# When the near/far offset count is taken on the tensor engine and decided on the vector engine within the deformable-sampling loop

A Trainium2 kernel in raw Bass, reviewed for correctness before it was run.

## The reference

~~~python
import numpy as np
import jax
import jax.numpy as jnp
def _softmax(x, axis=-1):
    return jax.nn.softmax(x, axis=axis)
def _gelu(x):
    return jax.nn.gelu(x, approximate=True)
def _silu(x):
    return jax.nn.silu(x)
def _sigmoid(x):
    return jax.nn.sigmoid(x)
def _layernorm(x, axis=-1, eps=1e-05):
    m = jnp.mean(x, axis=axis, keepdims=True)
    v = jnp.var(x, axis=axis, keepdims=True)
    return (x - m) / jnp.sqrt(v + eps)
def _scatter_add(tgt, idx, src, axis=0):
    return tgt.at[idx].add(src)
def _segment_sum(src, seg, n):
    return jax.ops.segment_sum(src, seg, n)
kernel_name = 'mk_conv_attn_hybrid_d2_conv_nchw128_r4_524494'
def setup_inputs(seed: int=0):
    np.random.seed(seed)
    _w = jnp.asarray
    def _rec_inputs():
        import jax
        import jax.numpy as jnp
        _gk = jax.random.key(seed)
        x = -0.0002928 + 1 * jax.random.normal(jax.random.fold_in(_gk, 1), (8, 32, 16, 16), jnp.float32)
        return x
    x = _rec_inputs()
    def _L0_conv_setup():
        import jax, jax.numpy as jnp
        from jax import lax
        import numpy as np
        K = 3
        STRIDE = 1
        PAD = 1
        DIL = 1
        def _deform_conv(x, w_off, b_off, w_dcn):
            B, C, H, W = x.shape
            Ho = (H + 2 * PAD - DIL * (K - 1) - 1) // STRIDE + 1
            Wo = (W + 2 * PAD - DIL * (K - 1) - 1) // STRIDE + 1
            KK = K * K
            offset = lax.conv_general_dilated(x, w_off, window_strides=(STRIDE, STRIDE), padding=[(PAD, PAD), (PAD, PAD)], rhs_dilation=(DIL, DIL), dimension_numbers=('NCHW', 'OIHW', 'NCHW'))
            offset = offset + b_off[None, :, None, None]
            off = offset.reshape(B, KK, 2, Ho, Wo)
            dy, dx = (off[:, :, 0], off[:, :, 1])
            ky, kx = jnp.meshgrid(jnp.arange(K), jnp.arange(K), indexing='ij')
            ky = (ky.reshape(-1) * DIL).astype(x.dtype)
            kx = (kx.reshape(-1) * DIL).astype(x.dtype)
            base_y = (jnp.arange(Ho) * STRIDE - PAD).astype(x.dtype)[None, :, None] + ky[:, None, None]
            base_x = (jnp.arange(Wo) * STRIDE - PAD).astype(x.dtype)[None, None, :] + kx[:, None, None]
            y = base_y[None] + dy
            xc = base_x[None] + dx
            y0 = jnp.floor(y)
            x0 = jnp.floor(xc)
            wy = y - y0
            wx = xc - x0
            y0i = y0.astype(jnp.int32)
            x0i = x0.astype(jnp.int32)
            def sample_one(xb, y0i, x0i, wy, wx):
                xf = xb.reshape(C, H * W)
                def corner(iy, ix):
                    valid = (iy >= 0) & (iy < H) & (ix >= 0) & (ix < W)
                    idx = jnp.clip(iy, 0, H - 1) * W + jnp.clip(ix, 0, W - 1)
                    v = jnp.take(xf, idx.reshape(-1), axis=1).reshape(C, KK, Ho, Wo)
                    return v * valid[None].astype(xb.dtype)
                v00 = corner(y0i, x0i)
                v01 = corner(y0i, x0i + 1)
                v10 = corner(y0i + 1, x0i)
                v11 = corner(y0i + 1, x0i + 1)
                return v00 * (1 - wy) * (1 - wx) + v01 * (1 - wy) * wx + v10 * wy * (1 - wx) + v11 * wy * wx
            sampled = jax.vmap(sample_one)(x, y0i, x0i, wy, wx)
            w = w_dcn.reshape(w_dcn.shape[0], C, KK)
            return jnp.einsum('bckhw,ock->bohw', sampled, w)
        key = jax.random.key(seed)
        k1, k2, k3, k4 = jax.random.split(key, 4)
        B, C, H, W, Co = (8, 32, 16, 16, 32)
        x = jax.random.normal(k1, (B, C, H, W), jnp.float32)
        w_off = jax.random.normal(k2, (2 * K * K, C, K, K), jnp.float32) * 0.01
        b_off = jax.random.normal(k3, (2 * K * K,), jnp.float32) * 0.01
        w_dcn = jax.random.normal(k4, (Co, C, K, K), jnp.float32) * (1.0 / np.sqrt(C * K * K))
        return {'x': x, 'w_off': w_off, 'b_off': b_off, 'w_dcn': w_dcn}
    _L0_conv_all = _L0_conv_setup()
    _L0_conv_in = {k: v for k, v in _L0_conv_all.items() if k in ('w_off', 'b_off', 'w_dcn')}
    del _L0_conv_all
    def _L1_attn_setup():
        import jax, jax.numpy as jnp
        import numpy as np
        B, N, D = (8, 512, 32)
        N_LAYER, N_HEAD = (4, 8)
        PARAMS_STD = 0.05
        def _attention(V, Q, Z):
            n = Z.shape[1]
            Attn = jnp.einsum('bni,ij,bmj->bnm', Z, Q, Z)
            values = jnp.einsum('ij,bnj->bni', V, Z)
            return jnp.einsum('bnm,bmi->bni', Attn, values) / n
        key = jax.random.key(seed)
        kz, kv, kq = jax.random.split(key, 3)
        Z = jax.random.normal(kz, (B, N, D), dtype=jnp.float32)
        v_matrix = PARAMS_STD * jax.random.normal(kv, (N_LAYER, N_HEAD, 1, D, D), dtype=jnp.float32)
        q_matrix = PARAMS_STD * jax.random.normal(kq, (N_LAYER, N_HEAD, 1, D, D), dtype=jnp.float32)
        return {'Z': Z, 'v_matrix': v_matrix, 'q_matrix': q_matrix}
    _L1_attn_all = _L1_attn_setup()
    _L1_attn_in = {k: v for k, v in _L1_attn_all.items() if k in ('v_matrix', 'q_matrix')}
    del _L1_attn_all
    def _L1_ffn_setup():
        import jax, jax.numpy as jnp
        import numpy as np
        B, S, D, E, H, O, K = (128, 512, 32, 16, 128, 32, 8)
        key = jax.random.key(seed)
        k0, k1, k2, k3 = jax.random.split(key, 4)
        x = jax.random.normal(k0, (B, S, D), dtype=jnp.float32)
        gate_w = jax.random.normal(k1, (E, D), dtype=jnp.float32) * (1.0 / np.sqrt(D))
        gate_b = jnp.zeros((E,), dtype=jnp.float32)
        weight1 = jax.random.uniform(k2, (E, D + 1, H), dtype=jnp.float32, minval=-1.0, maxval=1.0) * (1.0 / np.sqrt(D + 1))
        weight2 = jax.random.uniform(k3, (E, H + 1, O), dtype=jnp.float32, minval=-1.0, maxval=1.0) * (1.0 / np.sqrt(H + 1))
        return {'x': x, 'gate_w': gate_w, 'gate_b': gate_b, 'weight1': weight1, 'weight2': weight2}
    _L1_ffn_all = _L1_ffn_setup()
    _L1_ffn_in = {k: v for k, v in _L1_ffn_all.items() if k in ('gate_w', 'gate_b', 'weight1', 'weight2')}
    del _L1_ffn_all
    return {'x': x, 'L0_conv_w_off': _L0_conv_in['w_off'], 'L0_conv_b_off': _L0_conv_in['b_off'], 'L0_conv_w_dcn': _L0_conv_in['w_dcn'], 'L1_attn_v_matrix': _L1_attn_in['v_matrix'], 'L1_attn_q_matrix': _L1_attn_in['q_matrix'], 'L1_ffn_gate_w': _L1_ffn_in['gate_w'], 'L1_ffn_gate_b': _L1_ffn_in['gate_b'], 'L1_ffn_weight1': _L1_ffn_in['weight1'], 'L1_ffn_weight2': _L1_ffn_in['weight2']}
def reference(x, L0_conv_w_off, L0_conv_b_off, L0_conv_w_dcn, L1_attn_v_matrix, L1_attn_q_matrix, L1_ffn_gate_w, L1_ffn_gate_b, L1_ffn_weight1, L1_ffn_weight2):
    import jax
    import jax.numpy as jnp
    def _L0_conv_ref(x, w_off, b_off, w_dcn):
        import jax, jax.numpy as jnp
        from jax import lax
        import numpy as np
        K = 3
        STRIDE = 1
        PAD = 1
        DIL = 1
        def _deform_conv(x, w_off, b_off, w_dcn):
            B, C, H, W = x.shape
            Ho = (H + 2 * PAD - DIL * (K - 1) - 1) // STRIDE + 1
            Wo = (W + 2 * PAD - DIL * (K - 1) - 1) // STRIDE + 1
            KK = K * K
            offset = lax.conv_general_dilated(x, w_off, window_strides=(STRIDE, STRIDE), padding=[(PAD, PAD), (PAD, PAD)], rhs_dilation=(DIL, DIL), dimension_numbers=('NCHW', 'OIHW', 'NCHW'))
            offset = offset + b_off[None, :, None, None]
            off = offset.reshape(B, KK, 2, Ho, Wo)
            dy, dx = (off[:, :, 0], off[:, :, 1])
            ky, kx = jnp.meshgrid(jnp.arange(K), jnp.arange(K), indexing='ij')
            ky = (ky.reshape(-1) * DIL).astype(x.dtype)
            kx = (kx.reshape(-1) * DIL).astype(x.dtype)
            base_y = (jnp.arange(Ho) * STRIDE - PAD).astype(x.dtype)[None, :, None] + ky[:, None, None]
            base_x = (jnp.arange(Wo) * STRIDE - PAD).astype(x.dtype)[None, None, :] + kx[:, None, None]
            y = base_y[None] + dy
            xc = base_x[None] + dx
            y0 = jnp.floor(y)
            x0 = jnp.floor(xc)
            wy = y - y0
            wx = xc - x0
            y0i = y0.astype(jnp.int32)
            x0i = x0.astype(jnp.int32)
            def sample_one(xb, y0i, x0i, wy, wx):
                xf = xb.reshape(C, H * W)
                def corner(iy, ix):
                    valid = (iy >= 0) & (iy < H) & (ix >= 0) & (ix < W)
                    idx = jnp.clip(iy, 0, H - 1) * W + jnp.clip(ix, 0, W - 1)
                    v = jnp.take(xf, idx.reshape(-1), axis=1).reshape(C, KK, Ho, Wo)
                    return v * valid[None].astype(xb.dtype)
                v00 = corner(y0i, x0i)
                v01 = corner(y0i, x0i + 1)
                v10 = corner(y0i + 1, x0i)
                v11 = corner(y0i + 1, x0i + 1)
                return v00 * (1 - wy) * (1 - wx) + v01 * (1 - wy) * wx + v10 * wy * (1 - wx) + v11 * wy * wx
            sampled = jax.vmap(sample_one)(x, y0i, x0i, wy, wx)
            w = w_dcn.reshape(w_dcn.shape[0], C, KK)
            return jnp.einsum('bckhw,ock->bohw', sampled, w)
        return _deform_conv(x, w_off, b_off, w_dcn)
    def _L1_attn_ref(Z, v_matrix, q_matrix):
        import jax, jax.numpy as jnp
        import numpy as np
        B, N, D = (8, 512, 32)
        N_LAYER, N_HEAD = (4, 8)
        PARAMS_STD = 0.05
        def _attention(V, Q, Z):
            n = Z.shape[1]
            Attn = jnp.einsum('bni,ij,bmj->bnm', Z, Q, Z)
            values = jnp.einsum('ij,bnj->bni', V, Z)
            return jnp.einsum('bnm,bmi->bni', Attn, values) / n
        n_layer, n_head = (v_matrix.shape[0], v_matrix.shape[1])
        for i in range(n_layer):
            Zi = Z
            residues = jnp.zeros_like(Zi)
            for j in range(n_head):
                Vij = v_matrix[i, j, 0]
                Qij = q_matrix[i, j, 0]
                residues = residues + _attention(Vij, Qij, Zi)
            Z = Zi + residues / n_head
        return Z
    def _L1_ffn_ref(x, gate_w, gate_b, weight1, weight2):
        import jax, jax.numpy as jnp
        import numpy as np
        B, S, D, E, H, O, K = (128, 512, 32, 16, 128, 32, 8)
        Bn, Sn, Dn = x.shape
        logits = jnp.einsum('bsd,ed->bse', x, gate_w) + gate_b
        probs = jax.nn.softmax(logits, axis=1)
        vals, idx = jax.lax.top_k(probs.transpose(0, 2, 1), K)
        topv = vals.transpose(0, 2, 1)
        topi = idx.transpose(0, 2, 1)
        flat_idx = topi.reshape(Bn, K * E)
        gathered = jnp.take_along_axis(x, flat_idx[:, :, None], axis=1)
        gathered = gathered.reshape(Bn, K, E, Dn)
        pooled = jnp.einsum('bked,bke->bed', gathered, topv)
        ones = jnp.ones((E, Bn, 1), dtype=x.dtype)
        h = jnp.concatenate([pooled.transpose(1, 0, 2), ones], axis=-1)
        h = jax.nn.gelu(jnp.einsum('ebd,edh->ebh', h, weight1), approximate=False)
        h = jnp.concatenate([h, ones], axis=-1)
        out = jnp.einsum('ebh,eho->ebo', h, weight2)
        out = out.transpose(1, 0, 2)
        weighted = jnp.einsum('beo,bke->bkeo', out, topv).reshape(Bn, K * E, O)
        outputs = jnp.zeros((Bn, Sn, O), dtype=x.dtype)
        outputs = outputs.at[jnp.arange(Bn)[:, None], flat_idx].add(weighted)
        return outputs
    def _gn(v, G=32, eps=1e-05):
        B_, C_, H_, W_ = v.shape
        g = v.reshape(B_, G, C_ // G, H_, W_)
        m = jnp.mean(g, axis=(2, 3, 4), keepdims=True)
        s = jnp.var(g, axis=(2, 3, 4), keepdims=True)
        return ((g - m) / jnp.sqrt(s + eps)).reshape(v.shape)
    def _ln_c(v, eps=1e-06):
        m = jnp.mean(v, axis=1, keepdims=True)
        s = jnp.var(v, axis=1, keepdims=True)
        return (v - m) / jnp.sqrt(s + eps)
    def _ln_t(v, eps=1e-05):
        m = jnp.mean(v, axis=-1, keepdims=True)
        s = jnp.var(v, axis=-1, keepdims=True)
        return (v - m) / jnp.sqrt(s + eps)
    def _to_tokens(v):
        B_, C_, H_, W_ = v.shape
        return v.reshape(B_, C_, H_ * W_).transpose(0, 2, 1)
    def _from_tokens(t, like):
        B_, C_, H_, W_ = like.shape
        return t.transpose(0, 2, 1).reshape(B_, C_, H_, W_)
    x = x + _L0_conv_ref(_gn(x), L0_conv_w_off, L0_conv_b_off, L0_conv_w_dcn)
    t = _to_tokens(x)
    t = t + _L1_attn_ref(_ln_t(t), L1_attn_v_matrix, L1_attn_q_matrix)
    t = t + _L1_ffn_ref(_ln_t(t), L1_ffn_gate_w, L1_ffn_gate_b, L1_ffn_weight1, L1_ffn_weight2)
    x = _from_tokens(t, x)
    return x
_drawn_inputs = setup_inputs
def setup_inputs(seed=0):
    import zlib
    import numpy as np
    out = dict(_drawn_inputs(seed))
    spreads = {'L1_ffn_gate_b': (0.0, 0.8)}
    factors = {'L0_conv_b_off': 4.851, 'L1_ffn_gate_w': 8.0, 'L1_ffn_weight1': 8.0, 'L1_ffn_weight2': 8.0}
    for name, (base, spread) in spreads.items():
        noise = np.random.default_rng([zlib.crc32(name.encode()), seed]).standard_normal(out[name].shape)
        drawn = base * np.exp(spread * noise) if base else spread * noise
        out[name] = jnp.asarray(drawn.astype(out[name].dtype))
    for name, factor in factors.items():
        out[name] = (out[name] * factor).astype(out[name].dtype)
    return out
~~~

## The kernel before

This version deadlocked:

~~~text
DeadlockException: Deadlock detected!
simulate(): machine quiescent with 14 timeline(s) still parked — deadlock:
  core 0 I-1230: parked on SemWait { wait: SyncWait { sync_type: semaphore, id: 132, ant_name: Some("smp1_done"), wait_mode: sem_ge_imm, wait_value: Some(5), wait_reg: None }, receive_overhead_ns: 12 }
  core 0 I-190: parked on SemWait { wait: SyncWait { sync_type: semaphore, id: 125, ant_name: Some("near_mm"), wait_mode: sem_ge_imm, wait_value: Some(1), wait_reg: None }, receive_overhead_ns: 7 }
  core 0 I-192: parked on DeviceAcquire { device: Engine { engine: DVE, component: WAIT_STAGE }, role: OTHER, parts: DeviceParts { mask: 65535, mode: 0 } }
  core 0 I-194: parked on DeviceAcquire { device: Engine { engine: DVE, component: WAIT_STAGE }, role: OTHER, parts: DeviceParts { mask: 65535, mode: 0 } }
  core 0 I-196: parked on DeviceAcquire { device: Engine { engine: DVE, component: WAIT_STAGE }, role: OTHER, parts: DeviceParts { mask: 65535, mode: 0 } }
  core 0 I-198: parked on DeviceAcquire { device: Engine { engine: DVE, component: WAIT_STAGE }, role: OTHER, parts: DeviceParts { mask: 65535, mode: 0 } }
  core 0 I-200: parked on DeviceAcquire { device: Engine { engine: DVE, component: WAIT_STAGE }, role: OTHER, parts: DeviceParts { mask: 65535, mode: 0 } }
  core 0 I-202: parked on DeviceAcquire { device: Engine { engine: DVE, component: WAIT_STAGE }, role: OTHER, parts: DeviceParts { mask: 65535, mode: 0 } }
[cut]
~~~

Parts that the change does not touch are left out, as marked.

~~~python
from contextlib import ExitStack
import numpy as np
import concourse.bass as bass
from concourse import mybir
F32 = mybir.dt.float32
ACT = mybir.ActivationFunctionType
ALU = mybir.AluOpType
AX = mybir.AxisListType
B, C, H, W = 8, 32, 16, 16
T = H * W
TAPS, KS = 9, 3
LAYERS, HEADS = 4, 8
E, HID, TOPK = 16, 128, 8
EPS = 1e-5
P = 128
GB = P // C
G = B // GB
HALVES = T // P
HR = H // HALVES
BR = 2
BP = BR * W
QB = HR // BR
WR = 4
WP = WR * W
OC = 2 * TAPS
PAIRS = GB
PN = G * PAIRS
CHUNKS = H - 2 * WR + 1
D = WR + W
HB = 4
RING = 3
def first_row(j, ky):
    return min(max(BR * j - 2 + ky, 0), H - WR)
def constants():
# ... lines 35 to 51 left out
    t["image_expert"] = np.tile(img[:, None] == np.arange(GB), (1, E))
# ... lines 53 to 57 left out
FIRST = ("identity", "dx_base", "dy_base")
def build(nc, ap):
# ... lines 60 to 62 left out
    with ExitStack() as ctx:
        def sb(name, shape):
            return ctx.enter_context(nc.sbuf_tensor(name, shape, F32))
        def sem(name):
            return ctx.enter_context(nc.semaphore(name))
# ... lines 68 to 98 left out
        is_far = ctx.enter_context(nc.sbuf_tensor("is_far", [1, 1], mybir.dt.int32))
# ... lines 100 to 130 left out
        bank = [ctx.enter_context(nc.psum_tensor(f"bank{i}", [P, 512], F32)) for i in range(8)]
# ... lines 132 to 160 left out
        BEFORE_WINDOWS = 2
        def ring_use(n):
            return KS * (n + 1) + (KS if n >= BEFORE_WINDOWS else 0)
        WINDOW_USE = (0, KS * (BEFORE_WINDOWS + 1))
# ... lines 165 to 184 left out
        FFN_IN = 16 * 6
# ... lines 186 to 194 left out
        def _(dve):
# ... lines 196 to 240 left out
            def largest(g):
                dve.wait_ge(s["off_done"], g + 1)
                dve.tensor_reduce(near_max[:, g:g + 1],
                                  off_t[g][:].rearrange("p h (u a) -> p (h u) a", a=2)[:, :, 0], AX.X, ALU.max,
                                  apply_absolute_value=True).then_inc(s["near_max"], 1)
            def count_near():
                dve.wait_ge(s["near_max"], G)
                dve.tensor_scalar(near_max[:], near_max[:], 1.0, 0.0, ALU.is_le, ALU.add,
                                  accum_out=near_n[:]).then_inc(s["near_n"], 1)
            def decide():
                dve.wait_ge(s["near_mm"], 1)
                dve.tensor_scalar(is_far[:], bank[7][0:1, 0:1], float(G * P), None,
                                  ALU.is_lt).then_inc(s["near_done"], 1)
            def product(n):
                g, b = divmod(n, PAIRS)
                if n >= HB:
                    dve.wait_ge(s["ring_mm"], ring_use(n - HB) + KS)
# ... lines 258 to 264 left out
            def sampled(n):
                g, b = divmod(n, PAIRS)
                dve.wait_ge(s["smp_mm"], n + 1)
                dve.tensor_copy(samp[g][:, b, :, P:2 * P],
                                smp_ps[(2 * n + 1) % 3][0:KS * C, 0:KS * P].rearrange("p (k t) -> p k t", k=KS)
                                ).then_inc(s["smp1_done"], 1)
            def x1_sum(g, q):
                dve.wait_ge(q["co_mm"], g + 1)
                dve.tensor_tensor(x1[g][:], conv_ps[:, 0:T], x_in[g][:], ALU.add).then_inc(q["x1_done"], 1)
            def far_hats(g, h):
                o = off_t[g][:, h].rearrange("p (u a) -> p u a", a=2)[:, :, 0]
                link(dve.scalar_tensor_tensor(
                    out=hat_all[:].rearrange("p (b k) q -> p b k q", b=GB),
                    in0=at["dy_all"].rearrange("p (k q) -> p k q", k=TAPS).unsqueeze(1).broadcast_to([P, GB, TAPS, H]),
                    scalar=float(HR * h),
                    in1=o.rearrange("p (b k) -> p b k", b=GB).unsqueeze(3).broadcast_to([P, GB, TAPS, H]),
                    op0=ALU.add, op1=ALU.add))
                link(dve.scalar_tensor_tensor(out=abs_all[:], in0=hat_all[:], scalar=-1.0, in1=hat_all[:], op0=ALU.mult,
                                              op1=ALU.max))
                link(dve.tensor_scalar(hat_all[:], abs_all[:], 1.0, 1.0, ALU.min, ALU.subtract))
            def far_product(g, h, b, ky):
                n = ((g * HALVES + h) * GB + b) * KS + ky
                if n:
                    dve.wait_ge(far["ring_mm"], n)
                u = slice(b * TAPS + ky * KS, b * TAPS + (ky + 1) * KS)
                out = hats[:, 0:2].rearrange("p i k m -> p (i k m)")[:, 0:KS * T].rearrange("p (k r q) -> p k r q", k=KS, r=H)
                dve.tensor_tensor(out, hat_all[:, u].unsqueeze(3).broadcast_to([P, KS, H, W]),
                                  hat[g][:, h, u, WR:D].unsqueeze(2).broadcast_to([P, KS, H, W]),
                                  ALU.mult).then_inc(far["prod"], 1)
            def far_convolve():
                dve.wait_ge(s["rep_done"][0], 1)
                dve.wait_ge(s["qg_done"][0], 1)
                for g in range(G):
                    for h in range(HALVES):
                        if g or h:
                            dve.wait_ge(far["prod"], (g * HALVES + h) * GB * KS)
                        far_hats(g, h)
                        for b in range(GB):
                            for ky in range(KS):
                                far_product(g, h, b, ky)
                    x1_sum(g, far)
                ln_variance(0, 0, far)
                ln_scale(0, 0, far)
                gram_start(0, far)
                dve.wait_ge(far["rep_done"][0], 1)
                dve.wait_ge(far["qg_done"][0], 1)
            seg = lambda a: a.rearrange("p (s c) -> p s c", c=C)
            def ln_variance(n, g, q=s):
                st = lambda k: ln_s[:, n, k, g, :]
                dve.wait_ge(q["ln_sq"][g], n + 1)
                dve.tensor_reduce(st(1), seg(ln_sq[g][:]), AX.X, ALU.add).then_inc(q["ln_var"][g], 1)
            def ln_scale(n, g, q=s):
                st = lambda k: ln_s[:, n, k, g, :]
                dve.wait_ge(q["ln_var"][g], n + 1)
                link(dve.tensor_scalar(st(2), st(1), 1.0 / C, EPS, ALU.mult, ALU.add))
                inverse_root(st(2), st(4), q["ln_std"][g], n + 1, st(3), st(5), st(0), st(6))
                dve.tensor_tensor(seg(z_t[n][g][:].rearrange("p h q -> p (h q)")), seg(tok_ps[g][:, 0:T]),
                                  st(6).unsqueeze(2).broadcast_to([P, 2 * GB, C]), ALU.mult).then_inc(q["zt_done"][g], 1)
            def gram_start(g, q=s):
                dve.wait_ge(q["gram_mm"][g], 1)
                dve.tensor_tensor(gram[g][:], tok_ps[g][:, 0:P], at["same_image"], ALU.mult).then_inc(q["gram_done"][g], 1)
            def chain_part(l, g):
                dve.wait_ge(s["part_mm"][g], l + 1)
                dve.scalar_tensor_tensor(out=part[g][:], in0=chain_ps[g][:, 0:P], scalar=1.0 / (T * HEADS),
                                         in1=at["first_identity"], op0=ALU.mult, op1=ALU.add).then_inc(s["part_done"][g], 1)
            def chain_step(l, g):
                dve.wait_ge(s["step_mm"][g], l + 1)
                dve.tensor_tensor(step[g][:], chain_ps[g][:, P:2 * P], at["same_image"],
                                  ALU.mult).then_inc(s["step_done"][g], 1)
            def chain_gram(l, g):
                dve.wait_ge(s["ga_mm"][g], l + 1)
                dve.tensor_tensor(ga[g][:], rep_ps[g][:, P:2 * P], at["same_image"],
                                  ALU.mult).then_inc(s["ga_done"][g], 1)
            def chain_next(l, g):
                dve.wait_ge(s["next_mm"][g], l + 1)
                dve.tensor_copy(gram[g][:], chain_ps[g][:, 2 * P:3 * P]).then_inc(s["gram_done"][g], 1)
            def x2_sum(g):
                dve.wait_ge(s["att_mm"][g], 1)
                dve.tensor_tensor(x2[g][:], ch_ps[g][:, 0:T], x1[g][:], ALU.add).then_inc(s["x2_done"][g], 1)
            def experts():
                logit = logit_ps[0][:, 0:T]
                dve.wait_ge(s["lg_mm"], 1)
                dve.max(top[:], logit).then_inc(s["top_done"], 1)
                dve.wait_ge(s["top_done"], 1)
                dve.tensor_scalar(neg_max[:], top[:, 0:1], -1.0, None, ALU.mult).then_inc(s["top_done"], 1)
                link(dve.match_replace(logit_r[:], top[:], logit, -3.0e38))
                issue(dve.tensor_tensor(chosen[:], logit, logit_r[:], ALU.not_equal))
                dve.wait_ge(s["prob_done"], 1)
                link(dve.reciprocal(prob_s[:, 1:2], prob_s[:, 0:1]))
                for h in range(2):
                    q = slice(h * P, (h + 1) * P)
                    dve.scalar_tensor_tensor(out=route[:, q], in0=prob[:, q], scalar=prob_s[:, 1:2], in1=chosen[:, q],
                                             op0=ALU.mult, op1=ALU.mult).then_inc(s["route_done"], 1)
                for g in range(G):
                    dve.wait_ge(s["pl_mm"], g + 1)
                    dve.tensor_tensor(pool_d[:, g], pool_ps[g][:, 0:GB * E], at["image_expert"],
                                      ALU.mult).then_inc(s["pl_done"], 1)
                dve.wait_ge(s["sp_mm"], 1)
                dve.tensor_tensor(pool_e[:].rearrange("p e (g b) -> p g e b", g=G),
                                  bank[5][:, 0:P].rearrange("p (g n) -> p g n", g=G)
                                  .rearrange("p g (e b) -> p g e b", e=E),
                                  at["quarter_expert"].unsqueeze(1).unsqueeze(3).broadcast_to([P, G, E, GB]),
                                  ALU.mult).then_inc(s["sp_done"], 1)
                dve.wait_ge(s["ex_mm"], 1)
                for g in range(G):
                    b = slice(g * GB, (g + 1) * GB)
                    dve.tensor_tensor(ex_d[:, b], bank[7][:, 0:C].unsqueeze(1).broadcast_to([P, GB, C]),
                                      at["own_image"][:, b].unsqueeze(2).broadcast_to([P, GB, C]),
                                      ALU.mult).then_inc(s["ex_done"], 1)
                for g in range(G):
                    dve.wait_ge(s["y_mm"], g + 1)
                    dve.tensor_tensor(y[g][:], ch_ps[g][:, 0:T], x2[g][:], ALU.add).then_inc(s["y_done"], 1)
            for g in range(G):
                group_norm(g)
            dve.wait_ge(s["tab0_in"], 16)
            for h in range(HALVES):
                dve.wait_ge(s["off_mm"], h + 1)
                distance(0, h, off_ps[h][:, 0:GB * OC])
            for h in range(HALVES):
                hat_values(0, h)
            product(0)
            product(1)
            dve.wait_ge(s["off_done"], 2)
            for h in range(HALVES):
                distance(1, h, off_t[1][:, h])
            product(2)
            for h in range(HALVES):
                hat_values(1, h)
            product(3)
            for g in range(G):
                largest(g)
            count_near()
            for n in range(HB, PN):
                product(n)
                sampled(n - HB)
            decide()
            x1_sum(0, s)
            sampled(PN - 4)
            sampled(PN - 3)
            ln_variance(0, 0)
            ln_scale(0, 0)
            sampled(PN - 2)
            sampled(PN - 1)
            gram_start(0)
            x1_sum(1, s)
            dve.wait_ge(s["near_done"], 1)
            far_flag = dve.value_load(is_far[0:1, 0:1], min_val=0, max_val=1)
            near_own = own.copy()
            own.update(sem=far["vector_op"], n=0)
            with dve.If(far_flag):
                far_convolve()
            own.update(near_own)
            chain_part(0, 0)
            chain_step(0, 0)
            chain_gram(0, 0)
            ln_variance(0, 1)
            ln_scale(0, 1)
            gram_start(1)
            chain_part(1, 0)
            for l in range(1, LAYERS):
                chain_step(l, 0)
                if l < LAYERS - 1:
                    chain_gram(l, 0)
                chain_part(l - 1, 1)
                if l == LAYERS - 1:
                    x2_sum(0)
                chain_step(l - 1, 1)
                chain_gram(l - 1, 1)
                chain_next(l - 1, 1)
                if l < LAYERS - 1:
                    chain_part(l + 1, 0)
            ln_variance(1, 0)
            ln_scale(1, 0)
            chain_part(LAYERS - 1, 1)
            chain_step(LAYERS - 1, 1)
            x2_sum(1)
            ln_variance(1, 1)
            ln_scale(1, 1)
            dve.wait_ge(s["ffn_in"], FFN_IN)
            experts()
        @block.scalar
        def _(act):
            act.dma_start(w_off[:], ap["w_off"]).then_inc(s["woff_in"], 16)
            act.wait_ge(s["eps_set"], 1)
            act.activation(prob[:, 0:1], eps[:, 0:1], ACT.Sqrt).then_inc(s["act_table"], 1)
            def group_norm(g):
                act.wait_ge(s["gn_var"], g + 1)
                act.activation(gn_r[:, g, 1:2], gn_mv[:, g, 1:2], ACT.Sqrt, bias=eps[:, 0:1]).then_inc(s["gn_std"], 1)
            def shifted(g):
                act.wait_ge(s["pad_done"], g + 1)
                gn = gn_x[g][:, 1, 1:H + 1, :]
                act.copy(gn_x[g][:, 0, 1:H + 1, 1:W], gn[:, :, 0:W - 1]).then_inc(s["shift_done"], 1)
                act.copy(gn_x[g][:, 2, 1:H + 1, 0:W - 1], gn[:, :, 1:W]).then_inc(s["shift_done"], 1)
            def magnitude(g, h):
                i = g * HALVES + h
                act.wait_ge(s["dist"], 2 * (i + 1))
                act.activation(hat[g][:, h], hat[g][:, h], ACT.Abs).then_inc(s["abs"], 1)
            def keep_offsets(g):
                act.wait_ge(s["off_mm"], HALVES * (g + 1))
                if g == 0:
                    act.wait_ge(s["dist"], 2 * HALVES)
                for h in range(HALVES):
                    ins = act.copy(off_t[g][:, h], off_ps[g * HALVES + h][:, 0:GB * OC])
                ins.then_inc(s["off_done"], 1)
            def windows(g):
                for i in range(KS):
                    act.wait_ge(s["ring_mm"], WINDOW_USE[g] + i + 1)
                    act.copy(gn_t[g][:, KS * i:KS * (i + 1)].rearrange("p w q -> p (w q)"),
                             ring[i][:, 0:KS * P]).then_inc(s["evac"], 1)
            def weights(n):
                if n >= 2:
                    act.wait_ge(s["smp_mm"], n - 1)
                for i in range(KS):
                    act.wait_ge(s["ring_mm"], ring_use(n) + i + 1)
                    act.copy(wts[:, n % 2, i * KS * P:(i + 1) * KS * P], ring[i][:, 0:KS * P]).then_inc(s["evac"], 1)
            def sampled(n):
                g, b = divmod(n, PAIRS)
                act.wait_ge(s["smp_mm"], n + 1)
                act.copy(samp[g][:, b, :, 0:P],
                         smp_ps[2 * n % 3][0:KS * C, 0:KS * P].rearrange("p (k t) -> p k t", k=KS)
                         ).then_inc(s["smp0_done"], 1)
            def far_convolve():
                act.wait_ge(s["x1_done"], G)
                for g in range(G):
                    for h in range(HALVES):
                        for b in range(GB):
                            u = (g * HALVES + h) * GB + b
                            for ky in range(KS):
                                n = u * KS + ky
                                act.wait_ge(far["ring_mm"], n + 1)
                                for i in range(2):
                                    act.copy(wts[:, i, 0:KS * P], ring[i][:, 0:KS * P]).then_inc(far["evac"], 1)
                            act.wait_ge(far["smp_mm"], u + 1)
                            act.copy(samp[g][:, b, :, h * P:(h + 1) * P],
                                     smp_ps[0][0:KS * C, 0:KS * P].rearrange("p (k t) -> p k t", k=KS)
                                     ).then_inc(far["smp_done"], 1)
                ln_square(0, 0, far)
                ln_root(0, 0, far)
                chain_heads(0, 0, far)
                chain_repeat(0, 0, far)
            def ln_square(n, g, q=s):
                act.wait_ge(q["ln_mm"][g], n + 1)
                act.activation(ln_sq[g][:], tok_ps[g][:, 0:T], ACT.Square).then_inc(q["ln_sq"][g], 1)
            def ln_root(n, g, q=s):
                act.wait_ge(q["ln_var"][g], n + 1)
                act.activation(ln_s[:, n, 3, g, :], ln_s[:, n, 1, g, :], ACT.Sqrt, bias=eps[:, 0:1],
                               scale=1.0 / C).then_inc(q["ln_std"][g], 1)
            def z_copy(n, g):
                act.wait_ge(s["z_tr"][g], n + 1)
                act.copy(z[n][g][:], (ch_ps, tok_ps)[n][g][:, 0:T]).then_inc(s["z_done"][g], 1)
            def chain_heads(l, g, q=s):
                act.wait_ge(q["qg_mm"][g], l + 1)
                act.copy(qg[g][:], tok_ps[g][:, 0:HEADS * C]).then_inc(q["qg_done"][g], 1)
            def chain_repeat(l, g, q=s):
                act.wait_ge(q["rep_mm"][g], l + 1)
                act.copy(gram_r[g][:], rep_ps[g][:, 0:P]).then_inc(q["rep_done"][g], 1)
            def chain_next(l, g):
                act.wait_ge(s["next_mm"][g], l + 1)
                act.copy(gram[g][:], chain_ps[g][:, 2 * P:3 * P]).then_inc(s["gram_done"][g], 1)
            def chain_move(l, g):
                act.wait_ge(s["move_mm"][g], l + 1)
                act.copy(z[0][g][:], ch_ps[g][:, 0:T]).then_inc(s["move_done"][g], 1)
            for g in range(G):
                group_norm(g)
            for g in range(G):
                shifted(g)
            magnitude(0, 0)
            magnitude(0, 1)
            windows(0)
            keep_offsets(0)
            keep_offsets(1)
# ... lines 536 to 539 left out
            windows(1)
            for n in range(PN):
                sampled(n)
                if n == PN - 3:
                    ln_square(0, 0)
                if n + 2 < PN:
                    weights(n + 2)
                if n == PN - 3:
                    ln_root(0, 0)
            chain_heads(0, 0)
# ... lines 550 to 598 left out
        def _(pe):
# ... lines 600 to 643 left out
            def sample(n):
                g, b = divmod(n, PAIRS)
                if n == 0:
                    pe.wait_ge(s["off_done"], G)
# ... lines 648 to 651 left out
                pe.wait_ge(s["evac"], ring_use(n) + KS)
                if n == PAIRS:
                    pe.wait_ge(s["evac"], WINDOW_USE[1] + KS)
                for j in range(QB):
# ... lines 656 to 666 left out
            def contract(g, q):
                if q is far:
                    pe.wait_ge(far["smp_done"], GB * HALVES * (g + 1))
                else:
                    pe.wait_ge(s["smp0_done"], PAIRS * (g + 1))
                    pe.wait_ge(s["smp1_done"], PAIRS * (g + 1))
                    if g == 0:
                        pe.wait_ge(s["wk_in"], 16)
# ... lines 675 to 680 left out
                mm.then_inc(q["co_mm"], 1)
            def count_near():
                pe.wait_ge(s["tab1_in"], 16)
                pe.wait_ge(s["near_n"], 1)
# ... lines 685 to 705 left out
                                    mm = pe.matmul(smp_ps[0][ky * C:(ky + 1) * C, 0:KS * P],
                                                   gn_t[g][:, i * (CHUNKS - 1), b * C:(b + 1) * C], wts[:, i, 0:KS * P],
                                                   start=(i == 0), stop=(i == 1), tile_position=(0, ky * C))
                            mm.then_inc(far["smp_mm"], 1)
                    contract(g, far)
                center(0, 0, far)
                gram_start(0, far)
                chain_heads(0, 0, far)
                chain_repeat(0, 0, far)
                pe.wait_ge(far["rep_done"][0], 1)
                pe.wait_ge(far["qg_done"][0], 1)
            def center(n, g, q=s):
                src = (x1, x2)[n]
                if n == 0:
                    pe.wait_ge(q["x1_done"], g + 1)
                else:
                    pe.wait_ge(s["x2_done"][g], 1)
                for h in range(2):
                    mm = pe.matmul(tok_ps[g][:, h * P:(h + 1) * P], src[g][:, h * P:(h + 1) * P], at["center"],
                                   start=True, stop=True)
                mm.then_inc(q["ln_mm"][g], 1)
            def gram_start(g, q=s):
                pe.wait_ge(q["zt_done"][g], 1)
                for h in range(2):
                    mm = pe.matmul(tok_ps[g][:, 0:P], z_t[0][g][:, h, :], z_t[0][g][:, h, :], start=(h == 0), stop=(h == 1))
                mm.then_inc(q["gram_mm"][g], 1)
            def z_back(n, g):
                pe.wait_ge(s["zt_done"][g], n + 1)
                for h in range(2):
                    mm = pe.transpose((ch_ps, tok_ps)[n][g][:, h * P:(h + 1) * P], z_t[n][g][:, h, :], ident)
                mm.then_inc(s["z_tr"][g], 1)
            def chain_heads(l, g, q=s):
                pe.wait_ge(q["gram_done"][g], l + 1)
                pe.matmul(tok_ps[g][:, 0:HEADS * C], gram[g][:], q_t[:, l, :], start=True, stop=True).then_inc(q["qg_mm"][g], 1)
            def chain_part(l, g):
                pe.wait_ge(s["qg_done"][g], l + 1)
                if l == 0:
                    pe.wait_ge(s["vd_in"], 16)
                for k in range(HEADS // 4):
                    for r in range(4):
                        h = 4 * k + r
                        mm = pe.matmul(chain_ps[g][r * C:(r + 1) * C, 0:P], qg[g][:, h * C:(h + 1) * C], v_d[:, l, h, :],
                                       start=(k == 0), stop=(k == HEADS // 4 - 1), tile_position=(0, r * C),
                                       skip_group_check=True)
                mm.then_inc(s["part_mm"][g], 1)
            def chain_step(l, g):
                pe.wait_ge(s["part_done"][g], l + 1)
                pe.matmul(chain_ps[g][:, P:2 * P], at["spread"], part[g][:], start=True, stop=True).then_inc(s["step_mm"][g], 1)
            def chain_repeat(l, g, q=s):
                pe.matmul(rep_ps[g][:, 0:P], at["spread"], gram[g][:], start=True, stop=True).then_inc(q["rep_mm"][g], 1)
            def chain_gram(l, g):
                pe.wait_ge(s["rep_done"][g], l + 1)
                pe.matmul(rep_ps[g][:, P:2 * P], gram_r[g][:], part[g][:], start=True,
                          stop=True).then_inc(s["ga_mm"][g], 1)
            def chain_move(l, g, half):
                pe.wait_ge(s["step_done"][g], l + 1)
                if l:
                    pe.wait_ge(s["move_done"][g], l)
                else:
                    pe.wait_ge(s["z_done"][g], 1)
                q = slice(half * P, (half + 1) * P)
                mm = pe.matmul(ch_ps[g][:, q], step[g][:], z[0][g][:, q], start=True, stop=True)
                if half == 1:
                    mm.then_inc(s["move_mm"][g], 1)
            def chain_next(l, g):
                pe.wait_ge(s["step_done"][g], l + 1)
                pe.wait_ge(s["ga_done"][g], l + 1)
                pe.matmul(chain_ps[g][:, 2 * P:3 * P], step[g][:], ga[g][:], start=True, stop=True).then_inc(s["next_mm"][g], 1)
            def attend(g):
                pe.wait_ge(s["step_done"][g], LAYERS)
                pe.wait_ge(s["move_done"][g], LAYERS - 1)
                pe.matmul(ch_ps[g][:, 0:T], step[g][:], z[0][g][:], start=True, stop=True).then_inc(s["att_mm"][g], 1)
            def gate_start():
                pe.wait_ge(s["ffn_in"], FFN_IN)
                pe.wait_ge(s["z_done"][0], 2)
                for m in range(2):
                    pe.matmul(logit_ps[m][:, 0:T], at["expert_columns"][0:E, :], gate_b[:], start=True, stop=False)
                    pe.matmul(logit_ps[m][:, 0:T], gate_w[:, 0, :], z[1][0][:], start=False, stop=False)
            def experts():
                pe.wait_ge(s["z_done"][1], 2)
                for m in range(2):
                    pe.matmul(logit_ps[m][:, 0:T], gate_w[:, 1, :], z[1][1][:], start=False,
                              stop=True).then_inc(s["lg_mm"], 1)
                fill(8, bank[3])
                for h in range(2):
                    pe.wait_ge(s["route_done"], h + 1)
                    pe.transpose(route_ps[h][:, 0:P], route[:, h * P:(h + 1) * P], ident).then_inc(s["rt_mm"], 1)
                pe.matmul(bank[6][:, 0:P], b1[:], at["expert_columns"][0:E, :], start=True, stop=False,
                          skip_group_check=True)
                for h in range(2):
                    pe.wait_ge(s["rt_done"], h + 1)
                    for g in range(G):
                        mm = pe.matmul(pool_ps[g][:, 0:GB * E], z_t[1][g][:, h, :],
                                       route_t[:, h, :].rearrange("p (e i) -> p e i", e=E)[:, :, g * GB:(g + 1) * GB],
                                       start=(h == 0), stop=(h == 1))
                        if h == 1:
                            mm.then_inc(s["pl_mm"], 1)
                fill(2, bank[0])
                pe.wait_ge(s["pl_done"], G)
                pe.matmul(bank[5][:, 0:P], at["spread"], pool_d[:].rearrange("p g q -> p (g q)"), start=True,
                          stop=True).then_inc(s["sp_mm"], 1)
                fill(2, bank[0])
                pe.wait_ge(s["sp_done"], 1)
                for j in range(E // 4):
                    mm = pe.matmul(bank[6][:, 4 * B * j:4 * B * (j + 1)], w1[:, j, :],
                                   pool_e[:, 4 * j:4 * j + 4, :].rearrange("p e i -> p (e i)"), start=False,
                                   stop=(j == E // 4 - 1), skip_group_check=True)
                mm.then_inc(s["hid_mm"], 1)
                pe.matmul(bank[7][:, 0:C], at["expert_columns"][0:E, :], b2[:], start=True, stop=False,
                          skip_group_check=True)
                pe.wait_ge(s["hid_done"], 1)
                for e in range(4):
                    for q in range(4):
                        mm = pe.matmul(bank[7][q * 4 * B:(q + 1) * 4 * B, 0:C], hid_d[:, q, e * 4 * B:(e + 1) * 4 * B],
                                       w2[:, 4 * q + e, :], start=False, stop=(e == 3),
                                       tile_position=(0, q * 4 * B), skip_group_check=True)
                mm.then_inc(s["ex_mm"], 1)
                fill(2, bank[0])
                for g in range(G):
                    pe.wait_ge(s["ex_done"], g + 1)
                    pe.wait_ge(s["x2_done"][g], 1)
                    pe.matmul(ch_ps[g][:, 0:T], ex_d[:, g * GB:(g + 1) * GB, :].rearrange("p b o -> p (b o)"), route[:],
                              start=True, stop=True).then_inc(s["y_mm"], 1)
            keep_busy(4)
            offset_bias()
            keep_busy(1)
            offsets(0)
            windows(0)
            offsets(1)
            for n in range(PN):
                transposes(n)
                if n + 1 == BEFORE_WINDOWS:
                    windows(1)
                if n == PAIRS + 1:
                    contract(0, s)
                if n == PN - 1:
                    count_near()
                    center(0, 0)
                if n >= 1:
                    sample(n - 1)
            sample(PN - 1)
            gram_start(0)
            contract(1, s)
            pe.wait_ge(s["q_in"], 16)
            chain_heads(0, 0)
            chain_repeat(0, 0)
            pe.wait_ge(s["near_done"], 1)
            far_flag = pe.value_load(is_far[0:1, 0:1], min_val=0, max_val=1)
            with pe.If(far_flag):
                far_convolve()
            z_back(0, 0)
            chain_part(0, 0)
            center(0, 1)
            chain_step(0, 0)
            chain_gram(0, 0)
            chain_move(0, 0, 0)
            chain_next(0, 0)
            chain_move(0, 0, 1)
            chain_heads(1, 0)
            chain_repeat(1, 0)
            gram_start(1)
            chain_part(1, 0)
            z_back(0, 1)
            for l in range(1, LAYERS):
                chain_heads(l - 1, 1)
                chain_repeat(l - 1, 1)
                chain_step(l, 0)
                if l < LAYERS - 1:
                    chain_gram(l, 0)
                if l >= 2:
                    chain_move(l - 2, 1, 0)
                chain_part(l - 1, 1)
                if l < LAYERS - 1:
                    chain_next(l, 0)
                    chain_move(l, 0, 0)
                else:
                    attend(0)
                if l >= 2:
                    chain_move(l - 2, 1, 1)
                chain_step(l - 1, 1)
                chain_gram(l - 1, 1)
                if l < LAYERS - 1:
                    chain_move(l, 0, 1)
                    chain_heads(l + 1, 0)
                if l + 1 < LAYERS - 1:
                    chain_repeat(l + 1, 0)
                if l == LAYERS - 1:
                    center(1, 0)
                chain_next(l - 1, 1)
                if l < LAYERS - 1:
                    chain_part(l + 1, 0)
            chain_heads(LAYERS - 1, 1)
            chain_move(LAYERS - 2, 1, 0)
            chain_move(LAYERS - 2, 1, 1)
            chain_part(LAYERS - 1, 1)
            z_back(1, 0)
            chain_step(LAYERS - 1, 1)
            attend(1)
            center(1, 1)
            gate_start()
            z_back(1, 1)
            experts()
def kernel(x, L0_conv_w_off, L0_conv_b_off, L0_conv_w_dcn, L1_attn_v_matrix, L1_attn_q_matrix,
           L1_ffn_gate_w, L1_ffn_gate_b, L1_ffn_weight1, L1_ffn_weight2):
    import concourse.bacc as bacc
    from concourse.bass_utils import run_bass_kernel_spmd
    f = np.float32
    consts = constants()
    names = list(FIRST) + [n for n in consts if n not in FIRST]
    a = {"table": np.concatenate([consts[n] for n in names], axis=1)}
    a["x"] = np.asarray(x).reshape(G, P, T)
    wo = np.asarray(L0_conv_w_off).reshape(OC, C, TAPS).transpose(1, 2, 0)
    w = np.zeros((GB, C, TAPS, GB, OC), f)
    for b in range(GB):
        w[b, :, :, b] = wo
    a["w_off"] = w.reshape(P, TAPS, GB * OC)
    a["b_off"] = np.tile(np.asarray(L0_conv_b_off), GB)[None]
    a["w_c"] = np.ascontiguousarray(np.asarray(L0_conv_w_dcn).transpose(2, 1, 3, 0)).reshape(KS * C, KS, C)
    q = np.asarray(L1_attn_q_matrix)[:, :, 0].transpose(3, 0, 1, 2).reshape(C, LAYERS, HEADS * C)
    a["q_t"] = np.tile(q, (GB, 1, 1))
    v = np.asarray(L1_attn_v_matrix)[:, :, 0].transpose(3, 0, 1, 2)
    vd = np.zeros((GB, C, LAYERS, HEADS, GB, C), f)
    for b in range(GB):
        vd[b, :, :, :, b] = v
    a["v_d"] = vd.reshape(P, LAYERS, HEADS, P)
    gw = np.zeros((GB, C, G, E, B), f)
    for g in range(G):
        for b in range(GB):
            gw[b, :, g, :, g * GB + b] = np.asarray(L1_ffn_gate_w).T
    a["gate_w"] = gw.reshape(P, G, P)
    a["gate_b"] = np.repeat(np.asarray(L1_ffn_gate_b)[:, None], T, axis=1)
    w1, w2 = np.asarray(L1_ffn_weight1), np.asarray(L1_ffn_weight2)
    a["w1"] = np.ascontiguousarray(w1[:, :C].reshape(E // 4, P, HID).transpose(1, 0, 2))
    a["b1"] = np.ascontiguousarray(w1[:, C])
    a["w2"] = np.ascontiguousarray(w2[:, :HID].transpose(1, 0, 2))
    a["b2"] = np.ascontiguousarray(w2[:, HID])
    nc = bacc.Bacc("TRN2", target_bir_lowering=False, num_devices=1)
    ap = {n: nc.dram_tensor("in_" + n, v.shape, F32, kind="ExternalInput").ap() for n, v in a.items()}
    ap["out"] = nc.dram_tensor("out", (G, P, T), F32, kind="ExternalOutput").ap()
    build(nc, ap)
    r = run_bass_kernel_spmd(nc, [{"in_" + n: v for n, v in a.items()}], core_ids=[0])
    return r.results[0]["out"].reshape(B, C, H, W)
~~~

## The change

The kernel counts how many partitions have every vertical offset within one row, sums the count with a matmul into `bank[7]`, and turns it into the flag `is_far` that selects a dense fallback path. The change takes the count earlier, on the tensor engine's trip `n == PAIRS`, and lets the vector engine decide after `sampled(2)` instead of after the whole product loop. The decision then no longer stands between the last `sampled` of the loop and the evacuations that later `sample` calls need. Arithmetic and buffers stay as they were.

~~~diff
--- before.py
+++ after.py
@@ -396,9 +396,10 @@
             count_near()
             for n in range(HB, PN):
                 product(n)
                 sampled(n - HB)
-            decide()
+                if n == PN - 2:
+                    decide()
             x1_sum(0, s)
             sampled(PN - 4)
             sampled(PN - 3)
             ln_variance(0, 0)
@@ -837,10 +838,11 @@
                 if n + 1 == BEFORE_WINDOWS:
                     windows(1)
                 if n == PAIRS + 1:
                     contract(0, s)
+                if n == PAIRS:
+                    count_near()
                 if n == PN - 1:
-                    count_near()
                     center(0, 0)
                 if n >= 1:
                     sample(n - 1)
             sample(PN - 1)
~~~

## The check

The check is the build for the chip, then a run in the instruction-level simulator with its race detector on. The run must end, and the outputs must be finite and agree with the reference within bounds. The ways it can end:

A. it passes
B. a data race: two accesses to the same memory (SBUF, PSUM or DRAM) that nothing orders, a PSUM bank conflict among them
C. a semaphore race: a wait that different increments can meet, or an increment or clear that is not ordered with a wait and can change what the wait sees
D. deadlock or hang: instructions wait on each other for ever, whether the build finds the cycle, the simulator stops, or the run times out
E. NaN or inf turns up in an output or on the way
F. wrong values: finite, but they differ from the reference by more than the check allows
G. a read of memory that was never written or still holds another tile's data, or an access out of bounds
H. the build refuses the kernel: no space, an operand or instruction that the hardware rules do not allow, or a check of the builder such as low-precision accumulation
I. the chip stops the program with an error

## The review, before the run

Constants: `G=2`, `PAIRS=4`, `PN=8`, `HB=4`. PE now runs `count_near()` on trip 4. DVE now runs `decide()` on trip 6.

**The old cycle.** PE stood at a wait for `smp1_done >= 5`, and DVE stood in `decide()` on `near_mm`. The fifth `smp1_done` comes from DVE `sampled(4)`, which sat behind `decide()`. PE's count sat on trip 7. PE must therefore have been blocked before it, most likely in `sample(5)` on trip 6.

**The new order, walked through.**
- PE trip 4 runs `transposes(4)`, the count, then `sample(3)`. The count waits for `near_n`, which DVE raises before `product(4)`. `transposes(4)` already needs that product, so no new edge runs backwards.
- `tab1_in` is a DMA wait. It comes earlier than before, but nothing shown makes that load depend on the loop.
- DVE reaches `decide()` after `sampled(2)`, which needs `smp_mm >= 3`. That is `sample(2)`, on PE trip 3. `near_mm` then comes on trip 4.
- `sample(3)` can need at most `smp1_done >= 3`, and `sampled(2)` precedes `decide()`.
- `product(7)` waits for `ring_use(3)+KS = 18`, the end of `transposes(3)`. `sampled(3)` then needs `sample(3)`, and both are reachable.
- `contract(0)` on PE trip 5 waits for `smp1_done >= 4`, and DVE supplies it on trip 7. `x1_sum(0)`, `sampled(4)` and `sampled(5)` follow.
- `sample(5)` can now have its fifth increment. `center(0, 0)` has `x1_done`.
- ACT passes `ln_square`, `weights(7)` and `ln_root`. DVE passes `ln_scale`, then `sampled(6)` and `sampled(7)`. `sample(7)`, `gram_start(0)` and `contract(1)` complete.

**`bank[7]`, the place of least trust.** Its aliases are hidden, and the count now sits there from PE trip 4 until DVE trip 6.
- At this point three ring banks, three `smp_ps` banks, `conv_ps` and `tok_ps[0]` probably make up all eight. `bank[7]` is then most likely `tok_ps[0]` or `conv_ps`.
- If it is `tok_ps[0]`, the next writer is `center(0, 0)`. It waits for `x1_done`, raised by `x1_sum(0)` after `decide()`.
- If it is `conv_ps`, the next writer is `contract(0)`. It waits for `smp1_done >= 4`, and the fourth increment is `sampled(3)`, after `decide()` in DVE order.
- If it held an `off_ps` half earlier, the chain `off_done`, `near_max`, `near_n` orders the ACT copies before the count matmul. DVE's own `distance` reads come earlier in its program.
- A filler matmul into this bank inside hidden `transposes` or `sample` code would break this. The visible loop calls none.
- A ring or `smp_ps` alias would let the count destroy live data. The old position would have had the same defect.

**Accumulation bits.** By the Trainium skill's PSUM page, a starting matmul clears the written-bits of its bank and quadrant. The count falls between `transposes(4)` and `sample(3)`, and no visible accumulation group is open across that point.

**Semaphores.** `near_n`, `near_mm` and `near_done` are each raised once and waited for at 1. No `ring_mm`, `evac`, `smp0_done` or `smp1_done` count changes, so `ring_use` and `WINDOW_USE` still hold.

**`is_far`.** It is written once. The shown DVE and PE loads follow `wait_ge(s["near_done"], 1)`. The ACT side is hidden and unchanged.

**Numerics and branch.** `w_off` has spread 0.01 over 288 terms, so offsets have spread near 0.17. The bias adds about 0.05. The largest vertical offset should be near 0.8, so the count is 256 and `is_far` is 0. If the flag were 1, the far path has its own semaphores, and `own` is saved and restored. Its code is unchanged.

**Shapes and initialisation.** Both columns of `near_max` are written before `count_near` on DVE reads them. The `near_max` wait for `G` covers this. No operand changes.

**Residual risk.** The earlier run never got past this decision, so the branch and the later chain are not vouched for by it.

Chances: A 0.74, B 0.08, C 0.02, D 0.07, E 0.01, F 0.05, G 0.01, H 0.01, I 0.01.

Forecast: A

## The result

The version passed the check. It also gave the right result on a Trainium2 chip.

## Why

**The cycle that was removed.** The earlier run stopped with one wait at `smp1_done` >= 5 and one at `near_mm` >= 1. The only `near_mm` wait printed is in `decide()` on the vector engine. There the old code order was `sampled(3)`, `decide()`, `x1_sum(0, s)`, `sampled(PN - 4)`. With `PN = 8` the last of these is `sampled(4)`, which raises `smp1_done` for the fifth time, so the fifth increment stood behind `decide()`.

On the tensor engine the old `count_near()` came on trip 7, after trip 6 and its `sample(5)`. `near_mm` never came, so the `smp1_done` waiter, if it is on this engine, stood before the count. On that reading the tensor engine waited for `sampled(4)`, and the vector engine waited in `decide()` for the count. The exact line of the wait for 5 is left out, so `sample(5)` is only likely.

**Why the new order ends.** The tensor engine now counts on trip 4, after `transposes(4)` and before `sample(3)`. The vector engine raises `near_n` before `product(4)`. It reaches `decide()` after `sampled(2)`, whose `dve.wait_ge(s["smp_mm"], n + 1)` needs three samples. `sample(2)` runs on tensor trip 3, so it precedes the count. The fifth `smp1_done` still comes after `decide()`. Since the run ended, no wait for it stands before the new count.

**The count had to stand before `contract(0, s)`.** That call runs on trip `PAIRS + 1` = 5 and waits `pe.wait_ge(s["smp1_done"], PAIRS * (g + 1))`, which is 4. The fourth increment is `sampled(3)`, on vector trip 7, after `decide()` on trip 6. Had the new test read `n == PAIRS + 1`, the count would follow `contract(0, s)` in the same trip. The tensor engine would wait for `sampled(3)` while the vector engine waited in `decide()` for the count, which is a deadlock again (not run).

**`bank[7]`.** The count writes it and `decide()` reads it. The aliases are left out; two possible cases are worked out here.
- If it is `tok_ps[0]`, `center(0, 0)` is the next writer shown. It waits for `x1_done`, which `x1_sum(0, s)` raises after `decide()`.
- If it is `conv_ps`, `contract(0, s)` is the next writer shown. It waits for the fourth `smp1_done`, which now follows `decide()` in vector program order.

In the second case the move of `decide()` is needed as well. Moving only the count would end the visible cycle. However, `decide()` would then read after `sampled(3)`, with nothing shown to order it against `contract(0, s)` (not run).

**Counts.** In the printed lines `near_n` and `near_done` are each raised once, and every printed wait on them and on `near_mm` is at 1. The change adds no increment to `ring_mm`, `evac` or `smp1_done`, so `ring_use` still holds. For example, `product(7)` waits for `ring_use(3) + KS` = 18, reached by the end of `transposes(3)`.

**What is not settled.** The alias of `bank[7]`, the waits inside `transposes` and some of those inside `sample` are not printed. The input weights put the vertical offsets at a spread of roughly 0.18, so the flag should be 0 and the far branch most likely did not run. A count wrongly read as "near" would give the same output, so the passing values say little about the count itself.

## On a chip

The Trainium skill's PSUM page says that two engines on one bank and quadrant at once raise an error and spoil data. The stated chip run gave the right result, which shows no such harm in that run, on the path and input it took. The far branch probably stayed untaken there too; this last point rests on the code's input scales.

## The review in hindsight

The forecast was right. The deciding steps were the walk through both program orders, "`sampled(2)` precedes `decide()`", and the check of `contract(0)`: "the fourth increment is `sampled(3)`, after `decide()` in DVE order". That second step closes the reuse of the bank if `bank[7]` is `conv_ps`; the new deadlock risk on trip 5 is closed by the count standing on trip 4, before `contract(0, s)`.

The review also placed the old waiter with proper caution, "most likely in `sample(5)` on trip 6", since the wait itself is not printed. It found that `is_far` should be 0 and named the far path as not vouched for, which still stands after the pass.

Two things could have been stated more sharply. The bound on `sample(3)` matters less than it seems, because `sample(3)` follows the count on trip 4. The review also did not say that one trip later, after `contract(0, s)`, the count would have closed the cycle again. Neither changes the forecast.

## What to carry to other kernels

When a producer or a consumer is moved between two in-order engines, write down for each engine what stands before the moved wait and what stands behind it, with the semaphore values. Every increment that the producing engine needs from the consumer's engine before its signal, directly or through a third engine, must come ahead of the consumer's wait in that engine's program. Then check the scratch bank again: the reader must have finished before the increment that releases the bank's next writer. A passing run vouches only for the branch it took.
